# A change to a kernel

A Trainium2 kernel in raw Bass. Each change is traced through the code before it is run; then its result is given, and at the end why.

## The inputs

The reference program's inputs, by name, type and shape:

~~~text
x: float32 [2, 512, 1024]
ctx_4096: float32 [2, 1024, 1024]
L0_attn_Wq: float32 [1024, 1024]
L0_attn_Wk: float32 [1024, 256]
L0_attn_Wv: float32 [1024, 256]
L0_attn_Wo: float32 [1024, 1024]
L0_xattn_x1_scale: float32 [1]
L0_xattn_x1_zp: float32 [1]
L0_xattn_x2_scale: float32 [1]
L0_xattn_x2_zp: float32 [1]
L0_ffn_weight: float32 [1024, 1024]
L0_ffn_bias: float32 [1024]
~~~

## The kernel

This version passes the check below. Parts that the changes do not touch are left out, as marked.

~~~python
from contextlib import ExitStack
import numpy as np
import concourse.bass as bass
# ... lines 4 to 9 stand in the diff
P = 128
B, T, D = 2, 512, 1024
S2 = 1024
HEADS, KV, DH = 32, 8, 32
HG = HEADS // KV
HALF = DH // 2
KT = D // P
TT = T // P
NT = B * TT
NG = B * KV
VW = 2 * DH + 1
EPS = 1e-5
X_SCALE = 2.0 ** 6
W_SCALE = 2.0 ** 8
QK_SCALE = 2.0 ** 2
V_SCALE = 2.0 ** 4
P_LOG_SCALE = 12 * float(np.log(2.0))
# ... lines 27 to 29 left out
MAGIC = 1.5 * 2.0 ** 23
QMAX = 255.0
Q16MIN, Q16MAX, FRAC = -32768.0, 32767.0, 256.0
SEG = [0, 512, 1024, 896]
# ... lines 34 to 44 stand in the diff
    W_AT = np.cumsum([0] + [4 if p else 1 for p in PERMUTED]).tolist()
    with ExitStack() as es:
        def sb(name, shape, dt):
            return es.enter_context(nc.sbuf_tensor(name, shape, dt))
        def sem(name):
            return es.enter_context(nc.semaphore(name))
        xT = sb("xT", [P, 2, B * KT, T], F16)
# ... lines 52 to 54 left out
        x1 = wqx[:, :].rearrange("p (t n) -> p t n", t=NT)
        wo_reg = sb("wo_reg", [P, 2 * 8 * KT * P], F16)
        wo_sb = wo_reg[:, :].rearrange("p (s n k c) -> p s n k c", s=2, n=8, k=KT)
        ffT = wo_reg[:, :].rearrange("p (s k n) -> p s k n", s=2, k=KT)
# ... lines 59 to 61 left out
        vext = sb("vext", [P, TT, NG, VW], F16)
        rope = sb("rope", [P, 2, T], F32)
        ident = sb("ident", [P, P], F32)
        halves = sb("halves", [P, 4, P], F16)
        ident_h, ident_m, mask_s, mask_st = (halves[:, i, :] for i in range(4))
        ones_h = sb("ones_h", [P, P], F16)
        s1reg = sb("s1reg", [P, 8192], F32)
        stat = sb("stat", [P, NT, 2, 6], F32)
        mv = sb("mv", [P, NT, 2], F32)
        rt = sb("rt", [P, 6, NT], F32)
# ... lines 72 to 75 left out
        qs = sb("qs", [P, 20], F32)
# ... lines 77 to 79 left out
        ra = sb("ra", [P, 2, NT], F32)
# ... lines 81 to 88 left out
        xres = s1reg[:, 7168:8192].rearrange("p (s n) -> p s n", s=2)
        wkvf = wkv[:, :, :, :, :].rearrange("p s n k c -> p (s n k c)").bitcast(F32)
        ogrp = wkvf[:, 0:512].rearrange("p (t c) -> p t c", t=TT)
        osum = wkvf[:, 512:640].rearrange("p (t c) -> p t c", t=TT)
# ... lines 93 to 105 stand in the diff
        q2 = qstack[:, :, :].rearrange("p h t -> p (h t)").rearrange("p (k n) -> p k n", n=D)
        ps = es.enter_context(nc.psum_tensor("ps", [P, 8, 512], F32))
        st_ps = ps[:, 0:3, :].rearrange("p a n -> p (a n)")
        PV, OT, FILL, FLAG = 5, 6, 7, 0
# ... lines 110 to 121 left out
        norm_ready = sem("norm_ready")
# ... lines 123 to 134 left out
        pv_done, pvs_done, den_done = sem("pv_done"), sem("pvs_done"), sem("den_done")
        o_sum, o_norm = sem("o_sum"), sem("o_norm")
        ot_done, ot_hi, ot_lo = sem("ot_done"), sem("ot_hi"), sem("ot_lo")
        xres_in = [sem(f"xres_in{i}") for i in range(2)]
# ... lines 139 to 157 stand in the diff
        block = es.enter_context(nc.Block())
        def attention_c(eng, body):
# ... lines 160 to 171 left out
        def one(i):
            return bass.ds(i, 1)
# ... lines 174 to 177 left out
        def weight_parts(c, hl):
            reg, tile = (wkv, 2 * c) if c < 2 else (wq_sb, 2 * (c - 2)) if c < 6 else (wo_sb, 2 * (c - 6))
            src = wst[:, c % 2, :, :, :]
            if not PERMUTED[c]:
                return [(reg[:, hl, tile:tile + 2, :, :].rearrange("p n k c -> p (n k c)"),
                         src.rearrange("p n k c -> p (n k c)"))]
            return [(reg[:, hl, tile + n, :, 64 * f:64 * f + 64].rearrange("p k (h i) -> p k h i", h=HG),
                     src[:, n, :, :].rearrange("p k (h f i) -> p k h f i", h=HG, f=2)[:, :, :, f, :])
                    for n in range(2) for f in range(2)]
# ... lines 187 to 194 stand in the diff
            return ps[:, at:at + 2, :]
        def ctx_acc(t):
            return two_banks(4 if t < TT or t % 2 else 6)
        def ffn_acc(t):
# ... lines 199 to 216 stand in the diff
            return ap.rearrange("p a n -> p (a n)")
        @block.sync
        def _(sp):
            for t in range(TT):
                sp.dma_start(xin[:, t, :], x_tiles[:, t, :]).then_inc(xin_in[t], 16)
            for c in range(2):
                load_weight(sp, c)
            sp.dma_start(rope[:, :, :], rope_t.rearrange("s p t -> p s t")).then_inc(const_in, 16)
            sp.dma_start(halves[:, :, :], half_t.rearrange("s p t -> p s t")).then_inc(const_in, 16)
            for i, v in enumerate((s1, s2, z1, z2)):
                sp.dma_start(qs[:, i:i + 1], v.rearrange("(a n) -> a n", a=1).broadcast_to([P, 1])).then_inc(par_in, 16)
            for t in range(TT):
                sp.wait_ge(xt_done, 2 * t + 2)
                sp.dma_start(xin[:, t, :], x_tiles[:, TT + t, :]).then_inc(xin_in[t], 16)
# ... lines 231 to 261 left out
            for u in range(2):
                sp.dma_start(xres[:, u, :], x_tiles[:, 0, 512 * u:512 * u + 512]).then_inc(xres_in[u], 16)
            def body_d(G, g, tail, ahead, p, u):
                if ahead:
                    maxima(G + 1, (g + 1) * HG)
                if not (isinstance(g, int) and g == 0):
                    sp.wait_ge(wo_added, g)
                    v = 1 - u
# ... lines 270 to 276 stand in the diff
            def ffn_tile(i):
                sp.dma_start(fw_slot(i), ffn_tiles[:, i, :]).then_inc(stage_in[i], 16)
            def residual(c):
# ... lines 280 to 286 stand in the diff
                ffn_tile(i)
            sp.dma_start(bqm, ffn_b.rearrange("(a n) -> a n", a=1).broadcast_to([P, D])).then_inc(bias_in, 16)
            residual(9)
# ... lines 290 to 305 stand in the diff
        def _(act):
            act.dma_start(ident[:, :], ident_t).then_inc(ident_in, 16)
            def rstd(i):
                act.wait_ge(var_ready, i + 1)
                cols = ln_cols(i)
                nc.scalar.activation(rt[:, 1, cols], rt[:, 0, cols], ACT.Sqrt).then_inc(std_ready, 1)
            def xt_high(t):
                for h in range(2):
                    act.wait_ge(xt_done, 2 * t + h + 1)
                    dst = xT[:, 0, KT * (t // TT) + 4 * h:KT * (t // TT) + 4 * h + 4, P * (t % TT):P * (t % TT) + P]
                    nc.scalar.activation(dst, ps[:, 2 * (t % 2) + h, :].rearrange("p (k n) -> p k n", k=4),
                                         ACT.Copy).then_inc(xt_hi, 1)
# ... lines 318 to 325 left out
            def v_high(t):
                act.wait_ge(v_done, t + 1)
                nc.scalar.activation(vext[:, t % TT, KV * (t // TT):KV * (t // TT) + KV, 0:DH],
                                     ps[:, 4 + t % 2, 0:256].rearrange("p (k d) -> p k d", k=KV), ACT.Copy,
                                     scale=V_SCALE / (X_SCALE * W_SCALE)).then_inc(v_hi, 1)
            def normalise(t):
                act.wait_ge(norm_ready, t // 2 + 1)
                nc.scalar.activation(xin[:, t % TT, :], xin[:, t % TT, :], ACT.Identity, scale=rt[:, 4, t:t + 1],
                                     bias=rt[:, 5, t:t + 1]).then_inc(xn_ready, 1)
# ... lines 335 to 385 left out
            def exp(G, j):
# ... lines 387 to 389 left out
                nc.scalar.activation(ebuf[:, j % 2, :], st_ps[:, 0:SCORES], ACT.Exp, scale=EXP_SCALE,
                                     bias=P_LOG_SCALE).then_inc(e_done, 1)
            def p_high(G, j):
                act.wait_ge(e_done, G * 4 + (j + 1))
                if not (isinstance(G, int) and G == 0 and j < 2):
                    act.wait_ge(pv_done, G * 4 + (j - 1))
                nc.scalar.activation(ph[:, j % 2, :], ebuf[:, j % 2, :], ACT.Copy).then_inc(ph_done, 1)
            def pv_out(G, j):
                act.wait_ge(pv_done, G * 4 + (j + 1))
                if not (isinstance(G, int) and G == 0 and j < 2):
                    act.wait_ge(o_norm, G * 4 + (j - 1))
                nc.scalar.activation(pvs[:, j % 2, :, :], ps[:, PV, 0:TT * VW].rearrange("p (t c) -> p t c", t=TT),
                                     ACT.Copy).then_inc(pvs_done, 1)
            def ot_high(G):
                act.wait_ge(ot_done, G + 1)
                nc.scalar.activation(xT[:, 0, one(G), :], ps[:, OT:OT + 1, :], ACT.Copy).then_inc(ot_hi, 1)
            rope_high(10)
            max_row(0, True)
            rope_high(11)
# ... lines 409 to 416 stand in the diff
                    act.wait_ge(rope_mul, G + 12)
                nc.scalar.activation(qtile, ps[:, FILL, :], ACT.Copy).then_inc(q_out, 1)
            def body(G, g, tail, ahead, p=None, u=None):
                context = p is not None and not (isinstance(g, int) and g == 0)
# ... lines 421 to 444 left out
            act.wait_ge(par_ready, 1)
# ... lines 446 to 462 stand in the diff
                if t:
                    act.wait_ge(q1_sum, t)
                nc.scalar.activation(junk, q1[:, t % 2, :], ACT.Copy, accum_out=ra[:, 0, t:t + 1]).then_inc(q1_sum, 1)
            def q1t_copy(t):
                act.wait_ge(q1t_done, t + 1)
                b, tt = t // TT, t % TT
# ... lines 469 to 554 stand in the diff
            def link(ins):
                steps[0] += 1
                ins.then_inc(dve_step, 1)
                dve.wait_ge(dve_step, steps[0])
            def scalars():
                dve.wait_ge(par_in, 64)
                link(nc.vector.reciprocal(qs[:, 4:6], qs[:, 0:2]))
# ... lines 562 to 573 stand in the diff
                    link(nc.vector.bn_stats(stat[:, t, h, :], src[:, 512 * h:512 * h + 512]))
                link(nc.vector.bn_aggr(mv[:, t, :], stat[:, t, :, :]))
            def rstd(i, scale):
                c = ln_cols(i)
                nc.vector.tensor_scalar(rt[:, 0, c], mv[:, c, 1], EPS, None, ALU.add).then_inc(var_ready, 1)
                dve.wait_ge(std_ready, i + 1)
                link(nc.vector.reciprocal(rt[:, 2, c], rt[:, 1, c]))
                link(nc.vector.tensor_tensor(rt[:, 3, c], rt[:, 2, c], rt[:, 2, c], ALU.mult))
                link(nc.vector.tensor_tensor(rt[:, 3, c], rt[:, 3, c], rt[:, 0, c], ALU.mult))
                link(nc.vector.tensor_scalar(rt[:, 3, c], rt[:, 3, c], -0.5, 1.5, ALU.mult, ALU.add))
                link(nc.vector.scalar_tensor_tensor(rt[:, 4, c], rt[:, 2, c], scale, rt[:, 3, c], ALU.mult, ALU.mult))
                last = nc.vector.scalar_tensor_tensor(rt[:, 5, c], mv[:, c, 0], -1.0, rt[:, 4, c], ALU.mult, ALU.mult)
                if LN2 <= i < LN3:
                    link(last)
                    link(nc.vector.tensor_scalar(rt[:, 4, c], rt[:, 4, c], qs[:, 4:5], None, ALU.mult))
                    last = nc.vector.tensor_scalar(rt[:, 5, c], rt[:, 5, c], qs[:, 4:5], qs[:, 2:3], ALU.mult, ALU.add)
                last.then_inc(norm_ready, 1)
            def xt_low(t):
                for h in range(2):
                    dve.wait_ge(xt_hi, 2 * t + h + 1)
                    at = (slice(KT * (t // TT) + 4 * h, KT * (t // TT) + 4 * h + 4), slice(P * (t % TT), P * (t % TT) + P))
# ... lines 595 to 682 left out
            for n in range(4, 11):
# ... lines 684 to 688 left out
                if n + 2 < NCH:
# ... lines 690 to 699 stand in the diff
                    for k in i if ahead else ():
# ... lines 701 to 731 left out
            attention_d(dve, body_d)
# ... lines 733 to 747 stand in the diff
                                        ALU.subtract, ALU.mult).then_inc(cb_out, 1)
            def context_add(t):
                dve.wait_ge(xa_done, t + 1)
                dve.wait_ge(xa_prepared, t + 1)
                nc.vector.scalar_tensor_tensor(x1[:, t, :], flat(ctx_acc(t)), qs[:, 14:15], x1[:, t, :],
                                               ALU.mult, ALU.add).then_inc(xa_added, 1)
            def needs_low(b):
                dve.wait_ge(gram_done, b + 1)
                nc.vector.reduce_max(peak[:, b:b + 1], ps[:, FLAG, 0:P * (b + 1)], AX.X).then_inc(peak_done, 1)
                dve.wait_ge(peak_done, b + 1)
                nc.vector.tensor_scalar(ind[:, b:b + 1], peak[:, b:b + 1], 0.0, None, ALU.is_gt).then_inc(ind_ready, 1)
# ... lines 759 to 800 stand in the diff
                dve.wait_ge(wo_added, 2 * t + 2)
                stats(t, x1[:, t, :])
            def context_and_stats(t):
# ... lines 804 to 812 stand in the diff
            for t in range(TT):
                stats2(t)
# ... lines 815 to 885 stand in the diff
            for t in range(2, NT - 1):
# ... lines 887 to 890 left out
        def _(pool):
            nc.gpsimd.memset(vext[:, :, :, 2 * DH:VW], 1.0).then_inc(setup, 1)
# ... lines 893 to 941 left out
            def link(ins):
                steps[0] += 1
                ins.then_inc(pool_step, 1)
# ... lines 945 to 970 stand in the diff
            def xt(t):
# ... lines 972 to 1038 left out
            def values(G, j):
                low, before = pl_count(G, j)
# ... lines 1041 to 1043 left out
                for qt in range(TT):
                    for k in range(qt + 1):
                        at = SEG[k] + P * (qt - k)
# ... lines 1047 to 1158 left out
            def q1t(t):
                pe.wait_ge(q1_done, t + 1)
                if t:
                    pe.wait_ge(q1t_out, t)
                for k in range(KT):
                    last = nc.tensor.transpose(ps[:, 0, :].bitcast(F16)[:, P * k:P * k + P],
                                               q1[:, t % 2, P * k:P * k + P], ident_h)
                last.then_inc(q1t_done, 1)
# ... lines 1167 to 1178 left out
            def context(t):
                b, at = t // TT, slice(P * (t % TT), P * (t % TT) + P)
# ... lines 1181 to 1183 left out
                elif t == TT:
                    pe.wait_ge(wo_added, 2 * NT)
                else:
                    pe.wait_ge(xa_added, t if t < TT else t - 1)
                for k in range(KT):
                    for h in range(2):
# ... lines 1190 to 1227 stand in the diff
                mm(ps[:, FLAG, 256 + b:257 + b], ones_h[:, :], ind[:, b:b + 1], start=True, stop=True).then_inc(ind_sum, 1)
            def product(t, k, xs, ws, halves=range(2), **kw):
                b, at = t // TT, slice(P * (t % TT), P * (t % TT) + P)
                for h in halves:
# ... lines 1232 to 1242 stand in the diff
                    product(t, k, 0, 0, halves, start=(k == 0), stop=False)
            def low_products(t, low, halves=range(2)):
                if t % TT == 0:
                    pe.wait_ge(flag_ready, t // TT + 1)
                    low.append(pe.value_load(flag[0:1, t // TT:t // TT + 1]))
                with pe.If(low[-1] > 0):
                    for k in range(KT):
                        for xs, ws in ((0, 1), (1, 0), (1, 1)):
                            product(t, k, xs, ws, halves, start=False, stop=False)
                product(t, KT - 1, 0, 0, halves, start=False, stop=True).then_inc(acc_done, 1)
            def fixed_point(t, low, halves=range(2)):
                high_products(t, halves)
                low_products(t, low, halves)
            column_sums(0)
            out_transpose(NG - 1)
            for c in range(8, 16):
                pe.wait_ge(wo_added, max(c - 1, 8))
                t = P * (c // 2 - TT)
                if c == 8:
                    output(FILL, 1, slice(t, t + P), 0, range(KT - 1))
                    pe.wait_ge(ot_lo, NG)
                    output(FILL, 1, slice(t, t + P), 0, (KT - 1,)).then_inc(wo_done, 1)
                else:
# ... lines 1266 to 1322 stand in the diff
            low_products(TT, low)
            for t in range(TT + 1, NT - 1):
                fixed_point(t, low)
# ... lines 1326 to 1342 left out
INPUTS = ["x", "ctx_4096", "L0_attn_Wq", "L0_attn_Wk", "L0_attn_Wv", "L0_attn_Wo", "L0_xattn_x1_scale",
          "L0_xattn_x1_zp", "L0_xattn_x2_scale", "L0_xattn_x2_zp", "L0_ffn_weight", "L0_ffn_bias"]
def kernel(**inputs):
    import concourse.bacc as bacc
# ... lines 1347 to 1352 stand in the diff
    aps = [nc.dram_tensor("in_" + n, a.shape, mybir.dt.from_np(a.dtype), kind="ExternalInput").ap() for n, a in arrays.items()]
    out = nc.dram_tensor("out", (B, T, D), F32, kind="ExternalOutput").ap()
    build(nc, *aps, out)
    r = run_bass_kernel_spmd(nc, [{"in_" + n: a for n, a in arrays.items()}], core_ids=[0])
    return r.results[0]["out"]
~~~

## The check

Each version is built for the chip and then run in the instruction-level simulator with its race detector on. The run must end, and the outputs must be finite and agree with the reference within bounds. A version can fail by a data race, a semaphore race, a deadlock, NaN or inf, wrong values, a read of memory that it has not written, or a refusal by the build. The simulator fills memory that was never written with NaN and refuses most reads of bytes that still belong to an earlier tile.

## Change 1, to the kernel above

~~~diff
--- before.py
+++ after.py
@@ -4,6 +4,8 @@
 import concourse.mybir as mybir
 F32 = mybir.dt.float32
 F16 = mybir.dt.float16
+I16 = mybir.dt.int16
+U8 = mybir.dt.uint8
 ALU = mybir.AluOpType
 ACT = mybir.ActivationFunctionType
 AX = mybir.AxisListType
@@ -34,11 +36,11 @@
 SCORES = 1280
 QK_ROWS = 3 * DH
 ST_ROWS = QK_ROWS + 2
-def build(nc, x, ctx_in, wq, wk, wv, wo, s1, z1, s2, z2, ffn_w, ffn_b, rope_t, ident_t, half_t, out):
+def build(nc, x, ctx_in, wq, wk, wv, wo, s1, z1, s2, z2, ffn_wt, ffn_b, rope_t, ident_t, half_t, out):
     x_tiles = x.rearrange("b (t p) d -> p (b t) d", p=P)
     out_tiles = out.rearrange("b (t p) d -> p (b t) d", p=P)
     ctx_tiles = ctx_in.rearrange("b (k p) n -> p (b k) n", p=P)
-    ffn_tiles = ffn_w.rearrange("(n p) k -> p n k", p=P)
+    ffn_tiles = ffn_wt.rearrange("(k p) n -> p k n", p=P)
     w_src = [wk, wv] + [wq[:, 256 * c:256 * c + 256] for c in range(4)] + [wo[:, 256 * c:256 * c + 256] for c in range(4)]
     NCH = len(w_src)
     PERMUTED = [c == 0 or 2 <= c < 6 for c in range(NCH)]
@@ -93,13 +95,19 @@
         pvs = wkvf[:, 640:640 + 2 * TT * VW].rearrange("p (s t c) -> p s t c", s=2, t=TT)
         ctx_st = s1reg[:, 5120:7168].rearrange("p (s n) -> p s n", s=2)
         stage = s1reg[:, 0:4096].rearrange("p (s n) -> p s n", s=4)
-        xn = s1reg[:, 4096:6144].rearrange("p (s n) -> p s n", s=2)
+        acc16 = s1reg[:, 4096:5120].bitcast(I16).rearrange("p (s n) -> p s n", s=2)
+        out16 = s1reg[:, 5120:6144].bitcast(I16).rearrange("p (s n) -> p s n", s=2)
         tmp = s1reg[:, 6144:8192].rearrange("p (s n) -> p s n", s=2)
         qtile = wkvf[:, 1280:1792]
         ffn_out = [tmp[:, 0, :], tmp[:, 1, :], stage[:, 2, :], stage[:, 3, :]]
         fw_tiles = wkvf[:, 0:2048].rearrange("p (s n) -> p s n", s=2)
         junk = wkvf[:, 2048:2560].bitcast(F16)
         extra = wkvf[:, 2560:3584]
+        xq16 = wkvf[:, 0:1024].bitcast(I16).rearrange("p (s n) -> p s n", s=2)
+        bq16 = wkvf[:, 1024:1536].bitcast(I16)
+        bytes8 = wkvf[:, 3584:4096].bitcast(U8).rearrange("p (s n) -> p s n", s=2)
+        vbits = vext[:, :, :, :].rearrange("p t g c -> p (t g c)")[:, 0:4 * D].bitcast(I16).rearrange("p (s n) -> p s n", s=4)
+        fbits = s1reg[:, 4096:6144].bitcast(I16).rearrange("p (s n) -> p s n", s=4)
         cbz = kreg[:, 0:2048].rearrange("p (b n) -> p b n", b=B)
         bqm = kreg[:, 2048:3072]
         q1 = kreg[:, 3072:4096].bitcast(F16).rearrange("p (s n) -> p s n", s=2)
@@ -139,19 +147,18 @@
         wo_done, wo_added = sem("wo_done"), sem("wo_added")
         ctx_in = [sem(f"ctx_in{i}") for i in range(2)]
         stage_in = [sem(f"stage_in{i}") for i in range(8)]
-        ctx_affine, ctx_round, ctx_done = sem("ctx_affine"), sem("ctx_round"), sem("ctx_done")
+        ctx_byte, ctx_done = sem("ctx_byte"), sem("ctx_done")
         ln_affine = sem("ln_affine")
-        q1_round, q1_done = sem("q1_round"), sem("q1_done")
+        q1_done = sem("q1_done")
         q1_sum, q1t_done, q1t_out = sem("q1_sum"), sem("q1t_done"), sem("q1t_out")
         cb_done, cb_out = sem("cb_done"), sem("cb_out")
         xa_done, xa_prepared, xa_added = sem("xa_done"), sem("xa_prepared"), sem("xa_added")
-        fw_clip, fw_round = sem("fw_clip"), sem("fw_round")
-        fw_pool = sem("fw_pool")
+        fw_pool, fw_dve = sem("fw_pool"), sem("fw_dve")
+        fw_hi, fw_lo = sem("fw_hi"), sem("fw_lo")
         ft_done, ft_hi, ft_lo = sem("ft_done"), sem("ft_hi"), sem("ft_lo")
-        xq_clip, xq_round = sem("xq_clip"), sem("xq_round")
         par_ready, xn_ready, bias_in = sem("par_ready"), sem("xn_ready"), sem("bias_in")
-        acc_done, acc_scaled, out_clipped, out_scaled = sem("acc_done"), sem("acc_scaled"), sem("out_clipped"), sem("out_scaled")
-        out_pool, out_dve = sem("out_pool"), sem("out_dve")
+        acc_done, acc_floor, out_biased = sem("acc_done"), sem("acc_floor"), sem("out_biased")
+        out_dve = sem("out_dve")
         out_written = [sem(f"out_written{i}") for i in range(4)]
         gram_done = sem("gram_done")
         peak_done, ind_ready, ind_sum, flag_ready = sem("peak_done"), sem("ind_ready"), sem("ind_sum"), sem("flag_ready")
@@ -187,8 +194,10 @@
         def ln_cols(i):
             return slice(*LN_STEPS[i])
         FIRST_SCORES = {(8, 0): (0,), (8, 1): (1,), (9, 0): (2, 3), (9, 1): (4,), (10, 0): (5, 6), (10, 1): (7,)}
-        LN_STEPS = [(0, 2), (2, 4), (4, 6), (6, 8), (0, 4), (4, 6), (6, 8), (0, 4), (4, 8)]
-        LN2, LN2_45, LN2_67, LN3, LN3_B1 = range(4, 9)
+        LN_STEPS = [(0, 2), (2, 4), (4, 6), (6, 8), (0, 4), (4, 6), (6, 8), (0, 4), (4, 6), (6, 8)]
+        LN2, LN2_45, LN2_67, LN3, LN3_45, LN3_67 = range(4, 10)
+        def ln_step(base, t):
+            return base + (0 if t < TT else 1 if t < 6 else 2)
         def pl_count(G, j):
             return pl_done[j % 2], G * 2 + j // 2
         def two_banks(at):
@@ -199,18 +208,15 @@
             return two_banks(4 if t % 2 else 6)
         def fw_slot(i):
             return stage[:, i, :] if i < 4 else fw_tiles[:, i - 4, :] if i < 6 else extra if i == 6 else tmp[:, 0, :]
-        FT_ORDER = [0, 1, 2, 3, 4, 5, 8, 6, 7, 9, 10, 11, 12, 13, 14, 15]
-        def ft_units(tile):
-            return 2 * FT_ORDER.index(tile) + 2
-        def ft_bank(n):
-            return 1 + n % 3
-        def ft_dst(n, hl):
-            tile, ks = FT_ORDER[n // 2], slice(4 * (n % 2), 4 * (n % 2) + 4)
-            if tile < KT:
-                return ffT[:, hl, ks, P * tile:P * tile + P]
-            t = tile - KT
+        def fw_bits(k):
+            return vbits[:, k, :] if k < 4 else fbits[:, k - 4, :]
+        def ft_bank(t):
+            return 1 + t % 3
+        def ft_dst(t, hl):
             b = t // TT
-            return xT[:, hl, KT * b + ks.start:KT * b + ks.stop, P * (t % TT):P * (t % TT) + P]
+            return xT[:, hl, KT * b:KT * b + KT, P * (t % TT):P * (t % TT) + P]
+        def ft_bits(t):
+            return ps[:, ft_bank(t), :].bitcast(I16).rearrange("p (k n) -> p k n", k=KT)
         def half(h):
             return slice(512 * h, 512 * h + 512)
         def flat(ap):
@@ -270,7 +276,7 @@
                     sp.dma_start(xres[:, v:v + 1, :], x_tiles[:, one(p + u), 512 * v:512 * v + 512]).then_inc(xres_in[v], 16)
                 for e in range(2):
                     if not (isinstance(g, int) and g == 0):
-                        sp.wait_ge(ctx_done, g * 2 + (e - 1))
+                        sp.wait_ge(ctx_byte, g * 2 + (e - 1))
                     sp.dma_start(ctx_st[:, e:e + 1, :], ctx_tiles[:, one(g * 2 + e), :]).then_inc(ctx_in[e], 16)
             sp.wait_ge(scr_written, 32 * (NG + 4))
             attention_d(sp, body_d)
@@ -280,7 +286,7 @@
                 sp.wait_ge(wo_added, c - 1)
                 sp.dma_start(xres[:, c % 2, :], x_tiles[:, c // 2, 512 * (c % 2):512 * (c % 2) + 512]).then_inc(xres_in[c % 2], 16)
             def output_tile(t):
-                sp.wait_ge(out_pool, t + 1)
+                sp.wait_ge(out_dve, t + 1)
                 sp.dma_start(out_tiles[:, t, :], ffn_out[t % 4]).then_inc(out_written[t % 4], 16)
             sp.wait_ge(pv_done, 4 * NG)
             for i in range(4):
@@ -290,16 +296,15 @@
             sp.wait_ge(ot_done, NG)
             for i in range(4, 7):
                 ffn_tile(i)
-            sp.wait_ge(ctx_done, 2 * KT)
+            sp.wait_ge(ctx_byte, 2 * KT)
             ffn_tile(7)
             for c in range(10, 16):
                 residual(c)
-            for t in range(NT - 2):
+            for t in range(NT - 1):
                 output_tile(t)
             for h in range(2):
-                sp.wait_ge(out_dve, h + 1)
+                sp.wait_ge(out_dve, NT + h)
                 sp.dma_start(out_tiles[:, NT - 1, half(h)], ffn_out[3][:, half(h)]).then_inc(out_written[3], 16)
-            output_tile(NT - 2)
             for i in range(4):
                 sp.wait_ge(out_written[i], 48 if i == 3 else 32)
         @block.scalar
@@ -409,8 +414,10 @@
             act.wait_ge(w_lo, W_AT[NCH])
             def ctx(i, e, visit):
                 act.wait_ge(ctx_in[e], visit)
-                nc.scalar.activation(ctx_st[:, e, :], ctx_st[:, e, :], ACT.Identity, scale=qs[:, 5:6],
-                                     bias=qs[:, 3:4]).then_inc(ctx_affine, 1)
+                if not (isinstance(visit, int) and visit == 16):
+                    act.wait_ge(ctx_done, i - 1)
+                nc.scalar.activation(bytes8[:, e, :], ctx_st[:, e, :], ACT.Identity, scale=qs[:, 5:6],
+                                     bias=qs[:, 3:4]).then_inc(ctx_byte, 1)
             def q_copy(G):
                 act.wait_ge(proj_done, G + 13)
                 if not (isinstance(G, int) and G == 0):
@@ -446,17 +453,21 @@
             attention_d(act, body)
             pv_out(NG - 1, 3)
             ot_high(NG - 1)
-            def ln_apply(n):
-                t = n % NT
-                step = (LN3 + t // TT) if n >= NT else LN2 if t < TT else LN2_45 if t < 6 else LN2_67
-                act.wait_ge(norm_ready, step + 1)
-                if n == 0:
-                    act.wait_ge(ctx_done, 16)
-                if n >= NT + 2:
-                    act.wait_ge(ft_done, ft_units(KT + n - NT - 2))
-                elif n >= 2:
-                    act.wait_ge(q1_done, n - 1)
-                nc.scalar.activation(xn[:, n % 2, :], x1[:, t, :], ACT.Identity, scale=rt[:, 4, t:t + 1],
+            def ln_q1(t):
+                act.wait_ge(norm_ready, ln_step(LN2, t) + 1)
+                if t < 2:
+                    act.wait_ge(ctx_done, 15 + t)
+                else:
+                    act.wait_ge(q1_done, t - 1)
+                nc.scalar.activation(bytes8[:, t % 2, :], x1[:, t, :], ACT.Identity, scale=rt[:, 4, t:t + 1],
+                                     bias=rt[:, 5, t:t + 1]).then_inc(ln_affine, 1)
+            def ln_xq(t):
+                act.wait_ge(norm_ready, ln_step(LN3, t) + 1)
+                if t == 0:
+                    act.wait_ge(fw_dve, 1)
+                elif t >= 2:
+                    act.wait_ge(ft_done, t - 1)
+                nc.scalar.activation(xq16[:, t % 2, :], x1[:, t, :], ACT.Identity, scale=rt[:, 4, t:t + 1],
                                      bias=rt[:, 5, t:t + 1]).then_inc(ln_affine, 1)
             def q1_total(t):
                 act.wait_ge(q1_done, t + 1)
@@ -469,86 +480,89 @@
                 nc.scalar.activation(xT[:, 0, KT * b:KT * b + KT, P * tt:P * tt + P],
                                      ps[:, 0, :].bitcast(F16).rearrange("p (k n) -> p k n", k=KT),
                                      ACT.Copy).then_inc(q1t_out, 1)
-            def ft_high(n):
-                act.wait_ge(ft_done, n + 1)
-                nc.scalar.activation(ft_dst(n, 0), ps[:, ft_bank(n), :].rearrange("p (k n) -> p k n", k=4),
-                                     ACT.Identity, bias=qs[:, 12:13]).then_inc(ft_hi, 1)
-            def acc_scale(t):
+            def weight_int_high(k):
+                if k == 0:
+                    act.wait_ge(wo_done, 2 * NT)
+                if k < 4:
+                    act.wait_ge(fw_pool, k + 1)
+                else:
+                    act.wait_ge(fw_dve, k - 3)
+                nc.scalar.activation(ffT[:, 0, k, :], fw_bits(k), ACT.Copy).then_inc(fw_hi, 1)
+            def ft_high(t):
+                act.wait_ge(ft_done, t + 1)
+                nc.scalar.activation(ft_dst(t, 0), ft_bits(t), ACT.Copy).then_inc(ft_hi, 1)
+            def acc_shift(t):
                 act.wait_ge(acc_done, t + 1)
-                if t >= 4:
-                    act.wait_ge(out_written[t % 4], 16)
-                nc.scalar.activation(ffn_out[t % 4], flat(ffn_acc(t)), ACT.Identity, scale=1.0 / FRAC,
-                                     bias=qs[:, 13:14]).then_inc(acc_scaled, 1)
-            def acc_scale_half(h):
+                if t == 0:
+                    act.wait_ge(fw_lo, KT)
+                if t >= 2:
+                    act.wait_ge(out_biased, t - 1)
+                nc.scalar.activation(acc16[:, t % 2, :], flat(ffn_acc(t)), ACT.Identity, scale=1.0 / FRAC,
+                                     bias=qs[:, 13:14]).then_inc(acc_floor, 1)
+            def acc_shift_half(h):
                 t = NT - 1
                 act.wait_ge(acc_done, t + 1 + h)
                 if h == 0:
-                    act.wait_ge(out_written[t % 4], 16)
-                nc.scalar.activation(ffn_out[t % 4][:, half(h)], ffn_acc(t)[:, h, :], ACT.Identity, scale=1.0 / FRAC,
-                                     bias=qs[:, 13:14]).then_inc(acc_scaled, 1)
-            def out_scale(t):
-                act.wait_ge(out_clipped, t + 1)
-                nc.scalar.activation(ffn_out[t % 4], ffn_out[t % 4], ACT.Copy, scale=1.0 / FRAC).then_inc(out_scaled, 1)
-            def copies(first, last):
-                for n in range(first, last):
-                    ft_high(n)
+                    act.wait_ge(out_biased, t - 1)
+                nc.scalar.activation(acc16[:, t % 2, half(h)], ffn_acc(t)[:, h, :], ACT.Identity, scale=1.0 / FRAC,
+                                     bias=qs[:, 13:14]).then_inc(acc_floor, 1)
             for e in range(2):
                 ctx(14 + e, e, 16 * KV)
             rstd(LN2)
-            ln_apply(0)
+            ln_q1(0)
+            ln_q1(1)
             q1_total(0)
-            ln_apply(1)
             q1_total(1)
-            ln_apply(2)
+            q1t_copy(0)
+            ln_q1(2)
+            q1t_copy(1)
+            ln_q1(3)
+            q1_total(2)
+            q1t_copy(2)
+            q1_total(3)
+            q1t_copy(3)
             rstd(LN2_45)
-            for t in range(4):
-                q1t_copy(t)
-                q1_total(t + 2)
-                if t < 3:
-                    ln_apply(t + 3)
-            copies(0, 2)
+            ln_q1(4)
+            ln_q1(5)
+            q1_total(4)
             q1t_copy(4)
+            q1_total(5)
             rstd(LN2_67)
-            copies(2, 4)
-            ln_apply(6)
+            ln_q1(6)
+            ln_q1(7)
             q1t_copy(5)
-            ln_apply(7)
             q1_total(6)
-            copies(4, 6)
+            rstd(LN3)
             q1t_copy(6)
             q1_total(7)
-            copies(6, 8)
             q1t_copy(7)
-            copies(8, 10)
-            rstd(LN3)
-            ln_apply(NT)
-            copies(10, 12)
-            ln_apply(NT + 1)
-            copies(12, 14)
-            ln_apply(NT + 2)
-            copies(14, 18)
-            rstd(LN3_B1)
-            copies(18, 20)
-            ln_apply(NT + 3)
-            copies(20, 22)
-            ln_apply(NT + 4)
-            copies(22, 24)
-            ln_apply(NT + 5)
-            copies(24, 26)
-            ln_apply(NT + 6)
-            copies(26, 28)
-            ln_apply(NT + 7)
-            acc_scale(0)
-            copies(28, 30)
-            acc_scale(1)
-            copies(30, 32)
-            for t in range(2, NT - 1):
-                out_scale(t - 2)
-                acc_scale(t)
-            out_scale(NT - 3)
-            acc_scale_half(0)
-            acc_scale_half(1)
-            out_scale(NT - 2)
+            ln_xq(0)
+            ln_xq(1)
+            for k in range(4):
+                weight_int_high(k)
+            ft_high(0)
+            ln_xq(2)
+            ft_high(1)
+            ln_xq(3)
+            for k in range(4, KT):
+                weight_int_high(k)
+            ft_high(2)
+            ft_high(3)
+            rstd(LN3_45)
+            ln_xq(4)
+            ln_xq(5)
+            rstd(LN3_67)
+            ft_high(4)
+            ln_xq(6)
+            ft_high(5)
+            ln_xq(7)
+            acc_shift(0)
+            ft_high(6)
+            ft_high(7)
+            for t in range(1, NT - 1):
+                acc_shift(t)
+            acc_shift_half(0)
+            acc_shift_half(1)
         @block.vector
         def _(dve):
             steps = [0]
@@ -562,12 +576,11 @@
                 link(nc.vector.tensor_scalar(qs[:, 6:8], qs[:, 2:4], MAGIC, MAGIC, ALU.add, ALU.subtract))
                 link(nc.vector.tensor_scalar(qs[:, 6:8], qs[:, 6:8], 0.0, QMAX, ALU.max, ALU.min))
                 link(nc.vector.tensor_tensor(qs[:, 8:10], qs[:, 2:4], qs[:, 6:8], ALU.subtract))
-                link(nc.vector.tensor_scalar(qs[:, 10:12], qs[:, 6:8], MAGIC, None, ALU.add))
-                link(nc.vector.memset(qs[:, 12:13], -MAGIC))
                 link(nc.vector.memset(qs[:, 13:14], -(FRAC - 1) / (2 * FRAC)))
                 link(nc.vector.tensor_tensor(qs[:, 14:15], qs[:, 0:1], qs[:, 1:2], ALU.mult))
                 link(nc.vector.tensor_scalar(qs[:, 15:16], qs[:, 9:10], float(S2), None, ALU.mult))
                 link(nc.vector.tensor_tensor(qs[:, 16:17], qs[:, 9:10], qs[:, 14:15], ALU.mult))
+                link(nc.vector.tensor_scalar(qs[:, 18:19], qs[:, 16:17], -1.0, None, ALU.mult))
                 nc.vector.tensor_tensor(qs[:, 17:18], qs[:, 8:9], qs[:, 14:15], ALU.mult).then_inc(par_ready, 1)
             def stats(t, src):
                 for h in range(2):
@@ -690,10 +703,8 @@
                     weight_low(n + 2)
             rotate_b(11)
             def ctx(i, e):
-                dve.wait_ge(ctx_affine, i + 1)
-                nc.vector.tensor_scalar(ctx_st[:, e, :], ctx_st[:, e, :], MAGIC, MAGIC, ALU.add, ALU.max).then_inc(ctx_round, 1)
-                dve.wait_ge(ctx_round, i + 1)
-                nc.vector.tensor_scalar(q2[:, one(i), :], ctx_st[:, e:e + 1, :], MAGIC + QMAX, qs[:, 11:12], ALU.min,
+                dve.wait_ge(ctx_byte, i + 1)
+                nc.vector.tensor_scalar(q2[:, one(i), :], bytes8[:, e:e + 1, :], qs[:, 7:8], None,
                                         ALU.subtract).then_inc(ctx_done, 1)
             def attention(G, g, tail, ahead, context, late=lambda: None, middle=lambda: None):
                 def ahead_max(*i):
@@ -733,15 +744,13 @@
             wo_add(7, 1, FILL, 64)
             inverse_sum(NG - 1, 3)
             ot_low(NG - 1)
-            def q1_steps(t):
-                a = xn[:, t % 2, :]
+            def q1_zero_point(t):
                 dve.wait_ge(ln_affine, t + 1)
-                nc.vector.tensor_scalar(a, a, MAGIC, MAGIC, ALU.add, ALU.max).then_inc(q1_round, 1)
-                dve.wait_ge(q1_round, t + 1)
                 if t >= 2:
                     dve.wait_ge(q1t_done, t - 1)
                     dve.wait_ge(q1_sum, t - 1)
-                nc.vector.tensor_scalar(q1[:, t % 2, :], a, MAGIC + QMAX, qs[:, 10:11], ALU.min, ALU.subtract).then_inc(q1_done, 1)
+                nc.vector.tensor_scalar(q1[:, t % 2, :], bytes8[:, t % 2, :], qs[:, 6:7], None,
+                                        ALU.subtract).then_inc(q1_done, 1)
             def columns(b):
                 dve.wait_ge(cb_done, b + 1)
                 nc.vector.tensor_scalar(cbz[:, b, :], flat(two_banks(4)), qs[:, 15:16], qs[:, 17:18],
@@ -759,42 +768,39 @@
             def set_flag(b):
                 dve.wait_ge(ind_sum, b + 1)
                 nc.vector.tensor_copy(flag[:, b:b + 1], ps[:, FLAG, 256 + b:257 + b]).then_inc(flag_ready, 1)
-            def clip_round(ap, scale, clip_sem, n, round_sem):
-                nc.vector.tensor_scalar(ap, ap, scale, Q16MIN, ALU.mult, ALU.max).then_inc(clip_sem, 1)
-                dve.wait_ge(clip_sem, n)
-                return nc.vector.tensor_scalar(ap, ap, Q16MAX, MAGIC, ALU.min, ALU.add).then_inc(round_sem, 1)
-            def bias_steps():
+            def bias_int():
                 dve.wait_ge(bias_in, 16)
-                link(nc.vector.tensor_scalar(bqm, bqm, FRAC, Q16MIN, ALU.mult, ALU.max))
-                link(nc.vector.tensor_scalar(bqm, bqm, Q16MAX, MAGIC, ALU.min, ALU.add))
-                link(nc.vector.tensor_scalar(bqm, bqm, 2 * MAGIC, None, ALU.subtract))
-            def xq_steps(t):
-                dve.wait_ge(ln_affine, NT + t + 1)
-                nc.vector.tensor_scalar(xn[:, t % 2, :], xn[:, t % 2, :], Q16MIN, Q16MAX, ALU.max, ALU.min).then_inc(xq_clip, 1)
-                dve.wait_ge(xq_clip, t + 1)
-                nc.vector.tensor_scalar(xn[:, t % 2, :], xn[:, t % 2, :], MAGIC, None, ALU.add).then_inc(xq_round, 1)
-            def ft_low(n):
-                dve.wait_ge(ft_hi, n + 1)
-                nc.vector.scalar_tensor_tensor(ft_dst(n, 1), ps[:, ft_bank(n), :].rearrange("p (k n) -> p k n", k=4), MAGIC,
-                                               ft_dst(n, 0), ALU.subtract, ALU.subtract).then_inc(ft_lo, 1)
+                dve.wait_ge(fw_dve, 2)
+                link(nc.vector.tensor_scalar(bq16, bqm, FRAC, None, ALU.mult))
+            def weight_int(k):
+                dve.wait_ge(stage_in[k], 16)
+                if k == 4:
+                    dve.wait_ge(ctx_done, 2 * KT)
+                nc.vector.tensor_scalar(fw_bits(k), fw_slot(k), FRAC, None, ALU.mult).then_inc(fw_dve, 1)
+            def weight_int_low(k):
+                dve.wait_ge(fw_hi, k + 1)
+                nc.vector.tensor_tensor(ffT[:, 1, k, :], fw_bits(k), ffT[:, 0, k, :], ALU.subtract).then_inc(fw_lo, 1)
+            def ft_low(t):
+                dve.wait_ge(ft_hi, t + 1)
+                nc.vector.tensor_tensor(ft_dst(t, 1), ft_bits(t), ft_dst(t, 0), ALU.subtract).then_inc(ft_lo, 1)
             def layer_out(t):
-                a = ffn_out[t % 4]
-                dve.wait_ge(acc_scaled, t + 1)
-                link(nc.vector.tensor_scalar(a, a, MAGIC, MAGIC + Q16MIN, ALU.add, ALU.max))
-                link(nc.vector.scalar_tensor_tensor(a, a, MAGIC + Q16MAX, bqm, ALU.min, ALU.add))
-                nc.vector.tensor_scalar(a, a, Q16MIN, Q16MAX, ALU.max, ALU.min).then_inc(out_clipped, 1)
+                dve.wait_ge(acc_floor, t + 1)
+                nc.vector.tensor_tensor(out16[:, t % 2, :], acc16[:, t % 2, :], bq16, ALU.add).then_inc(out_biased, 1)
+                dve.wait_ge(out_biased, t + 1)
+                if t >= 4:
+                    dve.wait_ge(out_written[t % 4], 16)
+                nc.vector.scalar_tensor_tensor(ffn_out[t % 4], out16[:, t % 2, :], 1.0 / FRAC, x1[:, t, :],
+                                               ALU.mult, ALU.add).then_inc(out_dve, 1)
             def layer_out_half(h):
                 t = NT - 1
-                a = ffn_out[t % 4][:, half(h)]
-                dve.wait_ge(acc_scaled, t + 1 + h)
-                link(nc.vector.tensor_scalar(a, a, MAGIC, MAGIC + Q16MIN, ALU.add, ALU.max))
-                link(nc.vector.scalar_tensor_tensor(a, a, MAGIC + Q16MAX, bqm[:, half(h)], ALU.min, ALU.add))
-                link(nc.vector.tensor_scalar(a, a, Q16MIN, Q16MAX, ALU.max, ALU.min))
-                nc.vector.scalar_tensor_tensor(a, a, 1.0 / FRAC, x1[:, t, half(h)],
-                                               ALU.mult, ALU.add).then_inc(out_dve, 1)
-            def weight_round(i):
-                dve.wait_ge(stage_in[i], 16)
-                clip_round(fw_slot(i), FRAC, fw_clip, i + 1, fw_round)
+                dve.wait_ge(acc_floor, t + 1 + h)
+                nc.vector.tensor_tensor(out16[:, t % 2, half(h)], acc16[:, t % 2, half(h)], bq16[:, half(h)],
+                                        ALU.add).then_inc(out_biased, 1)
+                dve.wait_ge(out_biased, t + 1 + h)
+                if h == 0:
+                    dve.wait_ge(out_written[t % 4], 16)
+                nc.vector.scalar_tensor_tensor(ffn_out[t % 4][:, half(h)], out16[:, t % 2, half(h)], 1.0 / FRAC,
+                                               x1[:, t, half(h)], ALU.mult, ALU.add).then_inc(out_dve, 1)
             def output_add(c):
                 wo_add(c, c % 2, FILL - c % 2, 16 * (c // 2 + 1))
             def stats2(t):
@@ -804,9 +810,6 @@
                 context_add(t)
                 dve.wait_ge(xa_added, t + 1)
                 stats(t, x1[:, t, :])
-            def lows(first, last):
-                for n in range(first, last):
-                    ft_low(n)
             ctx(14, 0)
             ctx(15, 1)
             columns(0)
@@ -815,71 +818,58 @@
             rstd(LN2, 1.0)
             output_add(8)
             columns(1)
-            q1_steps(0)
+            q1_zero_point(0)
+            q1_zero_point(1)
             output_add(9)
             stats2(4)
-            weight_round(0)
-            q1_steps(1)
             output_add(10)
-            weight_round(1)
+            q1_zero_point(2)
+            weight_int(4)
             output_add(11)
+            q1_zero_point(3)
             stats2(5)
             rstd(LN2_45, 1.0)
-            q1_steps(2)
             output_add(12)
-            weight_round(2)
-            q1_steps(3)
-            weight_round(3)
             context_and_stats(0)
+            q1_zero_point(4)
             output_add(13)
             stats2(6)
-            q1_steps(4)
             context_and_stats(1)
-            weight_round(4)
+            q1_zero_point(5)
             output_add(14)
-            weight_round(5)
-            q1_steps(5)
+            weight_int(5)
+            weight_int(6)
             context_and_stats(2)
             output_add(15)
-            lows(0, 2)
             stats2(7)
             rstd(LN2_67, 1.0)
-            lows(2, 4)
-            q1_steps(6)
             context_and_stats(3)
-            q1_steps(7)
-            lows(4, 6)
+            q1_zero_point(6)
+            q1_zero_point(7)
+            rstd(LN3, FRAC)
+            weight_int(7)
             context_and_stats(4)
-            lows(6, 8)
+            for k in range(4):
+                weight_int_low(k)
             context_and_stats(5)
-            lows(8, 10)
-            rstd(LN3, FRAC)
-            xq_steps(0)
-            lows(10, 12)
+            rstd(LN3_45, FRAC)
+            ft_low(0)
+            ft_low(1)
             context_and_stats(6)
-            lows(12, 14)
-            xq_steps(1)
-            lows(14, 16)
+            for k in range(4, KT):
+                weight_int_low(k)
             context_and_stats(7)
-            lows(16, 18)
-            xq_steps(2)
-            rstd(LN3_B1, FRAC)
-            lows(18, 20)
-            xq_steps(3)
-            lows(20, 22)
-            xq_steps(4)
-            lows(22, 24)
-            xq_steps(5)
-            lows(24, 26)
+            rstd(LN3_67, FRAC)
+            ft_low(2)
+            ft_low(3)
             needs_low(0)
             set_flag(0)
-            xq_steps(6)
-            lows(26, 28)
-            bias_steps()
-            xq_steps(7)
-            lows(28, 30)
+            bias_int()
+            ft_low(4)
+            ft_low(5)
             layer_out(0)
-            lows(30, 32)
+            ft_low(6)
+            ft_low(7)
             needs_low(1)
             layer_out(1)
             set_flag(1)
@@ -945,26 +935,20 @@
                 pool.wait_ge(pool_step, steps[0])
             def corrections(t):
                 pool.wait_ge(q1_sum, t + 1)
-                link(nc.gpsimd.tensor_tensor(ra[:, 1, t:t + 1], ra[:, 0, t:t + 1], qs[:, 16:17], ALU.mult))
+                link(nc.gpsimd.tensor_tensor(ra[:, 1, t:t + 1], ra[:, 0, t:t + 1], qs[:, 18:19], ALU.mult))
                 pool.wait_ge(ln_affine, t + 1)
-                link(nc.gpsimd.tensor_tensor(x1[:, t, :], x1[:, t, :], ra[:, 1, t:t + 1].broadcast_to([P, D]), ALU.subtract))
+                link(nc.gpsimd.tensor_scalar(x1[:, t, :], x1[:, t, :], 1.0, ra[:, 1, t:t + 1], ALU.mult, ALU.add))
                 pool.wait_ge(cb_out, t // TT + 1)
                 nc.gpsimd.tensor_tensor(x1[:, t, :], x1[:, t, :], cbz[:, t // TT, :], ALU.subtract).then_inc(xa_prepared, 1)
-            def residual_add(t):
-                pool.wait_ge(out_scaled, t + 1)
-                nc.gpsimd.tensor_tensor(ffn_out[t % 4], ffn_out[t % 4], x1[:, t, :], ALU.add).then_inc(out_pool, 1)
-            def weight_round(i):
-                w = fw_slot(i)
-                pool.wait_ge(stage_in[i], 16)
-                link(nc.gpsimd.tensor_scalar(w, w, FRAC, Q16MIN, ALU.mult, ALU.max))
-                nc.gpsimd.tensor_scalar(w, w, Q16MAX, MAGIC, ALU.min, ALU.add).then_inc(fw_pool, 1)
+            def weight_int(k):
+                pool.wait_ge(stage_in[k], 16)
+                if k == 0:
+                    pool.wait_ge(pv_done, 4 * NG)
+                nc.gpsimd.tensor_scalar(fw_bits(k), fw_slot(k), FRAC, 0.0, ALU.mult, ALU.add).then_inc(fw_pool, 1)
+            for k in range(4):
+                weight_int(k)
             for t in range(NT):
-                if t == 6:
-                    weight_round(6)
                 corrections(t)
-            weight_round(7)
-            for t in range(NT - 1):
-                residual_add(t)
         @block.tensor
         def _(pe):
             mm = nc.tensor.matmul
@@ -1190,38 +1174,29 @@
                         last = mm(ctx_acc(t)[:, h, :], xT[:, 0, KT * b + k, at], q2[:, KT * b + k, 512 * h:512 * h + 512],
                                   start=(k == 0), stop=(k == KT - 1))
                 last.then_inc(xa_done, 1)
-            def ft(tile, src):
-                for h in range(2):
-                    n = ft_units(tile) - 2 + h
-                    if n >= 3:
-                        pe.wait_ge(ft_lo, n - 2)
-                    for k in range(4):
-                        last = nc.tensor.transpose(ps[:, ft_bank(n), P * k:P * k + P],
-                                                   src[:, P * (4 * h + k):P * (4 * h + k) + P], ident[:, :])
-                    last.then_inc(ft_done, 1)
-            def weight_transpose(i):
-                if i < 6:
-                    pe.wait_ge(fw_round, i + 1)
-                else:
-                    pe.wait_ge(fw_pool, i - 5)
-                ft(i, fw_slot(i))
             def xqt(t):
-                pe.wait_ge(xq_round, t + 1)
-                ft(KT + t, xn[:, t % 2, :])
+                pe.wait_ge(ln_affine, NT + t + 1)
+                if t >= 3:
+                    pe.wait_ge(ft_lo, t - 2)
+                bits = xq16[:, t % 2, :].bitcast(F16)
+                for k in range(KT):
+                    last = nc.tensor.transpose(ps[:, ft_bank(t), :].bitcast(F16)[:, P * k:P * k + P],
+                                               bits[:, P * k:P * k + P], ident_h)
+                last.then_inc(ft_done, 1)
             def gram(b, low, last=False):
-                for k in range(KT):
-                    g = mm(ps[:, FLAG, P * b:P * b + P], low(k), low(k), start=(gram_steps[b] == 0 and k == 0),
-                           stop=(last and k == KT - 1))
+                for i in range(KT):
+                    g = mm(ps[:, FLAG, P * b:P * b + P], low(i), low(i), start=(gram_steps[b] == 0 and i == 0),
+                           stop=(last and i == KT - 1))
                 gram_steps[b] += 1
                 if last:
                     g.then_inc(gram_done, 1)
-            def gram_weight(i):
-                pe.wait_ge(ft_lo, ft_units(i))
-                gram(0, lambda k: ffT[:, 1, k, P * i:P * i + P])
+            def gram_weight(k):
+                pe.wait_ge(fw_lo, k + 1)
+                gram(0, lambda i: ffT[:, 1, k, P * i:P * i + P])
             def gram_x(t):
                 b, at = t // TT, slice(P * (t % TT), P * (t % TT) + P)
-                pe.wait_ge(ft_lo, ft_units(KT + t))
-                gram(b, lambda k: xT[:, 1, KT * b + k, at], last=(t % TT == TT - 1))
+                pe.wait_ge(ft_lo, t + 1)
+                gram(b, lambda i: xT[:, 1, KT * b + i, at], last=(t % TT == TT - 1))
             gram_steps = [0, 0]
             def sum_flags(b):
                 pe.wait_ge(ind_ready, b + 1)
@@ -1232,11 +1207,11 @@
                     last = mm(ffn_acc(t)[:, h, :], xT[:, xs, KT * b + k, at], ffT[:, ws, k, 512 * h:512 * h + 512], **kw)
                 return last
             def high_products(t, halves=range(2)):
-                pe.wait_ge(ft_lo, ft_units(KT + t))
+                pe.wait_ge(ft_lo, t + 1)
                 if t == 0:
-                    pe.wait_ge(ft_lo, ft_units(KT - 1))
+                    pe.wait_ge(fw_lo, KT)
                 if t >= 2:
-                    pe.wait_ge(acc_scaled, t - 1)
+                    pe.wait_ge(acc_floor, t - 1)
                 else:
                     pe.wait_ge(xa_added, NT - 1 + t)
                 for k in range(KT - 1):
@@ -1266,57 +1241,46 @@
                     output(FILL - c % 2, 1, slice(t, t + P), c % 2, range(KT)).then_inc(wo_done, 1)
                 if c == 8:
                     column_sums(1)
-                if c == 15:
-                    weight_transpose(0)
-                if c >= 11:
-                    q1t(c - 11)
+                if 9 <= c < 13:
+                    q1t(c - 9)
+                if c == 14:
+                    q1t(4)
                 if c >= 12:
                     context(c - 12)
-            weight_transpose(1)
             q1t(5)
             context(4)
-            weight_transpose(2)
             q1t(6)
             context(5)
-            weight_transpose(3)
             q1t(7)
             context(6)
-            weight_transpose(4)
+            for k in range(4):
+                gram_weight(k)
             context(7)
-            weight_transpose(5)
-            gram_weight(0)
+            for k in range(4, KT):
+                gram_weight(k)
             xqt(0)
-            gram_weight(1)
-            gram_weight(2)
-            weight_transpose(6)
-            gram_weight(3)
-            gram_weight(4)
-            weight_transpose(7)
             xqt(1)
+            xqt(2)
+            gram_x(0)
             high_products(0)
-            gram_weight(5)
-            gram_weight(6)
-            gram_x(0)
-            xqt(2)
-            gram_weight(7)
+            xqt(3)
             gram_x(1)
-            xqt(3)
             high_products(1)
             gram_x(2)
+            gram_x(3)
             xqt(4)
-            gram_x(3)
+            sum_flags(0)
             low = []
+            low_products(0, low)
             xqt(5)
-            sum_flags(0)
-            low_products(0, low)
             gram_x(4)
             low_products(1, low)
-            xqt(6)
             gram_x(5)
             fixed_point(2, low)
+            xqt(6)
             xqt(7)
+            fixed_point(3, low)
             gram_x(6)
-            fixed_point(3, low)
             gram_x(7)
             high_products(TT)
             sum_flags(1)
@@ -1347,6 +1311,7 @@
     from concourse.bass_utils import run_bass_kernel_spmd
     nc = bacc.Bacc("TRN2", target_bir_lowering=False, num_devices=1)
     arrays = {name: np.ascontiguousarray(inputs[name]) for name in INPUTS}
+    arrays["L0_ffn_weight"] = np.ascontiguousarray(arrays["L0_ffn_weight"].T)
     arrays["rope"] = rope_tables()
     arrays["identity"] = np.eye(P, dtype=np.float32)
     arrays["halves"] = constant_halves()
~~~

### Trace

1. The diff, in order.
   - Header: adds I16 and U8, and reads the FFN weight transposed as `ffn_tiles` "(k p) n".
   - Aliases: `acc16`, `out16` and `fbits` in `s1reg` 4096:6144; `xq16`, `bq16` and `bytes8` in `wkvf`; `vbits` over `vext`.
   - Semaphores: `ctx_byte`, `fw_dve`, `fw_hi`, `fw_lo`, `acc_floor` and `out_biased` replace the clip and round ones.
   - Helpers: LN3 gets three steps; `ft_bank(t)` is per token tile over banks 1 to 3.
   - SP: waits on `ctx_byte` and `out_dve`.
   - ACT: `ctx`, `ln_q1`, `ln_xq`, `weight_int_high`, `ft_high`, `acc_shift`, and a new order.
   - DVE: `qs` columns, integer conversions, `weight_int_low`, `ft_low`, `layer_out`, and a new order.
   - Pool: `weight_int(0..3)` before `corrections`; `residual_add` is gone.
   - PE: weight transposes removed; `gram_weight` waits `fw_lo`; `xqt` transposes 16-bit data; new order.
   - Host: transposes the weight.

2. Aliases in `wkvf`. `bytes8` is 512 words, 2048 bytes, two slots of 1024 U8, at 3584:4096, beyond `extra` (2560:3584). `xq16` is 0:1024, inside weight tile k=4's slot; `ln_xq(0)` has `act.wait_ge(fw_dve, 1)`, and the first `fw_dve` increment is `weight_int(4)`, the reader of that slot. `bq16` at 1024:1536 lies in tile 5's slot; `bias_int` waits `fw_dve` 2, which is `weight_int(5)`. Both overlays are closed by those lines.

3. Aliases in `s1reg`. `fbits` slots are 4096:4608, 4608:5120, 5120:5632 and 5632:6144. The last two overlap `ctx_st[0]`, whose last reader is ACT `ctx(14)`. DVE waits `ctx_byte` 15 and 16 in its own `ctx` before any `weight_int`, so this is closed. `acc16` covers k=4,5, and `acc_shift(0)` waits `fw_lo` 8, after both readers. `out16` covers k=6,7 and is written after `acc_floor`, which follows that wait. `fw_slot(7)` is 6144:7168, over `ctx_st[1]`; SP waits `ctx_byte` 16. Closed.

4. `vbits` needs 4096 F16 elements; `vext` has 4*16*65 = 4160 per partition. Pool waits `pv_done` 64 before writing it, so the PE reads are over. It fits and is ordered.

5. The context bytes. SP may refill `ctx_st[e]` once `ctx_byte` reaches `g*2+(e-1)`: for g=1, e=0 this is 1, the first ACT read. ACT reuses `bytes8[e]` with `ctx_done >= i-1`: for i=2 this is 1, and for i=14 it is 13, the DVE read of i=12. The callers inside the attention body are left out. The last trips, i=14 and 15 with visit 128, balance.

6. Operands. `ft_low` takes one PSUM tensor and one SBUF tensor; the Trainium skill's PSUM page allows one PSUM tensor input on VectorE, and narrow reads. Pool reads only SBUF. `xqt` writes 1024 two-byte elements, exactly one 2 KiB bank, contiguously; that page says such a transpose writes the input dtype uncast. The rounding and saturation of integer output conversions are not stated by the Trainium skill. This stays a residual question.

7. Bank 0. Does `gram_weight(0)` overwrite it before `q1t_copy(7)` has read it? `fw_lo` 1 needs `fw_hi` 1, from `weight_int_high(0)`, which stands after `q1t_copy(7)` on ACT. The skill's PSUM page calls ScalarE's queue strict FIFO, which closes the question.

8. Progress up to the end of the context phase. PE `q1t(7)` needs `q1_done` 8 and `q1t_out` 7. ACT reaches `q1t_copy(6)` after `rstd(LN3)`, whose `var_ready` 8 comes from DVE after `q1_zero_point(7)`. That needs `ln_q1(7)`, which is earlier on ACT. DVE `rstd(LN3)` follows `context_and_stats(3)`, fed by `context(3)` at c=15. Then `weight_int(7)`, `context_and_stats(4)` and `weight_int_low(0..3)` follow. ACT `weight_int_high(0..3)` needs `wo_done` 16 and `fw_pool` 4, both available. So `fw_lo` reaches 4, and PE passes `gram_weight(0..3)`. `context_and_stats(5)` uses the earlier `context(5)` and raises `xa_added` to 6, so PE `context(7)` also issues. No stop so far.

9. The next PE items, in printed order, are `context(7)`, then `for k in range(4, KT): gram_weight(k)`, then `xqt(0)`. `gram_weight(4)` has `pe.wait_ge(fw_lo, k + 1)`, which is 5. Who gives the fifth increment? Only `weight_int_low(4)` on DVE, after `dve.wait_ge(fw_hi, k + 1)`, again 5. The fifth `fw_hi` comes only from ACT `weight_int_high(4)`.

10. ACT's order after `weight_int_high(3)` is `ft_high(0)`, `ln_xq(2)`, `ft_high(1)`, `ln_xq(3)`, and only then `weight_int_high(4..7)`. `ft_high(0)` begins with `act.wait_ge(ft_done, t + 1)`, which is 1. Does anything else increment `ft_done`? The old `ft` did so for weight tiles, but it is removed. The only remaining increment is `last.then_inc(ft_done, 1)` in `xqt`, and `xqt(0)` stands after `gram_weight(7)` on PE.

11. The cycle with values: PE at `gram_weight(4)` waits `fw_lo` 5 while it is 4. ACT at `ft_high(0)` waits `ft_done` 1 while it is 0. DVE, after `rstd(LN3_45)`, would stand at `ft_low(0)` waiting `ft_hi` 1, still ahead of its own `weight_int_low(4)`. DVE `rstd(LN3_45)` itself first waits `std_ready` 9 from ACT `rstd(LN3_45)`, which stands after `weight_int_high(7)` and `ft_high(3)`. So DVE stops even earlier, on the same blocked ACT queue. Could the TensorE reorder window let `xqt(0)` past? The tensor engine page allows only LDWEIGHTS to be pulled ahead; the matmuls stay in program order, and the wait holds the PE stream.

12. A second loop exists independently: DVE at `rstd(LN3_45)` waits for ACT, ACT's `ft_high(2)` needs `xqt(2)`, PE needs `fw_lo` 5 to 8, and those need DVE beyond that `rstd`. The output tail is never reached. `output_tile` waits `out_dve` t+1, and the halves wait 8 and 9; those counts agree.

13. Weighing. The overlays and counts above close. The integer conversions and the transpose of arbitrary 16-bit patterns carry some uncertainty, but the circular wait is certain on every schedule and precedes any output. The forecast is that PE, ACT and DVE stop for ever around `gram_weight(4)`, `ft_high(0)` and `rstd(LN3_45)`.

Verdict before the run: it deadlocks (chance of passing: 3 in 100).

### Result

The version deadlocked.

~~~text
DeadlockException: Deadlock detected!
simulate(): machine quiescent with 49 timeline(s) still parked — deadlock:
  core 0 I-1242: parked on SemWait { wait: SyncWait { sync_type: semaphore, id: 181, ant_name: Some("ft_done"), wait_mode: sem_ge_imm, wait_value: Some(1), wait_reg: None }, receive_overhead_ns: 8 }
  core 0 I-2709: parked on SemWait { wait: SyncWait { sync_type: semaphore, id: 113, ant_name: Some("std_ready"), wait_mode: sem_ge_imm, wait_value: Some(9), wait_reg: None }, receive_overhead_ns: 7 }
  core 0 I-422: parked on SemWait { wait: SyncWait { sync_type: semaphore, id: 190, ant_name: Some("out_dve"), wait_mode: sem_ge_imm, wait_value: Some(1), wait_reg: None }, receive_overhead_ns: 0 }
[cut]
~~~

## Why change 1 failed

Another version passed the same check. Against the failing version:

~~~diff
--- before.py
+++ after.py
@@ -547,8 +547,8 @@
             for k in range(4, KT):
                 weight_int_high(k)
             ft_high(2)
+            rstd(LN3_45)
             ft_high(3)
-            rstd(LN3_45)
             ln_xq(4)
             ln_xq(5)
             rstd(LN3_67)
@@ -852,15 +852,15 @@
             for k in range(4):
                 weight_int_low(k)
             context_and_stats(5)
-            rstd(LN3_45, FRAC)
             ft_low(0)
             ft_low(1)
             context_and_stats(6)
             for k in range(4, KT):
                 weight_int_low(k)
             context_and_stats(7)
+            rstd(LN3_45, FRAC)
+            ft_low(2)
             rstd(LN3_67, FRAC)
-            ft_low(2)
             ft_low(3)
             needs_low(0)
             set_flag(0)
@@ -1256,11 +1256,11 @@
             for k in range(4):
                 gram_weight(k)
             context(7)
-            for k in range(4, KT):
-                gram_weight(k)
             xqt(0)
             xqt(1)
             xqt(2)
+            for k in range(4, KT):
+                gram_weight(k)
             gram_x(0)
             high_products(0)
             xqt(3)
~~~

The message matches a circular wait built from program order and semaphores. PE runs `gram_weight(4)` before `xqt(0)`, and it waits `fw_lo` 5. The fifth increment needs `weight_int_high(4)` on ACT. ACT stands before that at `ft_high(0)`, waiting `ft_done` 1, and only `xqt` increments `ft_done`: the first parked line. DVE waits `std_ready` 9 in `rstd(LN3_45)` (index 8), ahead of `weight_int_low(4)`. ACT gives it only after `ft_high(3)`: the second line. SP waits `out_dve` 1. The PE wait is in the cut part, so it is likely.

The repair moves `gram_weight(4..7)` behind `xqt(0)` to `xqt(2)`, which frees `ft_high(0)` to `ft_high(2)` and `weight_int_high(4..7)`. Alone it would leave a loop (not run): `ft_high(3)` needs `xqt(3)`, behind `gram_weight(4)`, which needs `weight_int_low(4)` behind DVE's `rstd(LN3_45)`. Moving that `rstd` later on DVE, or ahead of `ft_high(3)` on ACT, breaks it. The repair does both. No wait is dropped, so this is a cure.

The rule comes from the code: an increment must not stand behind a wait that depends on it. The skill's hang page names unsatisfiable semaphore waits as a cause, so a chip would hang too (not run).

The trace in hindsight. Steps 9 to 11 decided it: `fw_lo` stops at 4, `ft_done` at 0, and DVE waits `std_ready` 9; the message prints the last two waits with values 1 and 9. Step 12's second loop is real, though it shares the PE wait at `gram_weight(4)` with the first. After the PE move alone it would persist through `ft_high(3)` and `xqt(3)`. The passing version has neither loop. Step 5 left the attention callers open because they are not printed. The doubts about integer conversion (steps 6 and 13) and 16-bit transposes (step 13) are settled for the simulator only, by the passing version, since its diff leaves those lines alone.

To carry over. When in-order queues are rescheduled by hand, follow each wait back through the instructions in front of its increment on the other engines until it ends, and repeat after one cycle is found, because a second may remain behind it.
